# A change to a kernel

A Trainium2 kernel in raw Bass. Each change is traced through the code before it is run; then its result is given, and at the end why.

## The inputs

From the reference program:

~~~python
kernel_name = 'mk_conv_attn_hybrid_d2_conv_nhwc512_r2_369eb1'
~~~

The reference program's inputs, by name, type and shape:

~~~text
x: float32 [8, 32, 32, 256]
L0_conv_w_qkv: float32 [256, 768]
L0_conv_q_gamma: float32 [32]
L0_conv_q_beta: float32 [32]
L0_conv_k_gamma: float32 [32]
L0_conv_k_beta: float32 [32]
L1_attn_w_qkv: float32 [768, 256]
L1_attn_w_agg: float32 [256, 256]
L1_attn_b_agg: float32 [256]
L1_ffn_gate_weight: float32 [1, 256, 8]
L1_ffn_experts: float32 [8, 256, 256]
~~~

## The kernel

This version passes the check below. Parts that the changes do not touch are left out, as marked.

~~~python
import numpy as np
import concourse.bass as bass
from concourse import mybir
from contextlib import ExitStack
F32 = mybir.dt.float32
F32R = mybir.dt.float32r
I32 = mybir.dt.int32
U32 = mybir.dt.uint32
ALU = mybir.AluOpType
ACT = mybir.ActivationFunctionType
AX = mybir.AxisListType
P = 128
B = 8
N = 1024
C = 256
T = N // P
CH = C // P
H = 8
DH = C // H
HG = P // DH
G = H // HG
E = 8
M = N // E
GROUP = C // 32
BANK = 512
QB = 256
NQB = N // QB
BLOCK_UNITS = T
UNITS = G * NQB * BLOCK_UNITS
SINKHORN_ITERS = 8
LN_EPS = 1e-5
CLIP = 1e-6
PICKED = 3
MAX_ROW = 3 * DH
RSQRT_SEED = 0x5F3759DF
SAFE_SCORE = 64.0
def spread(steps, slots):
    weights = [x[1] if x[0] == "rest" else WORK[x[0]] for x in steps]
    total, done, out = sum(weights), 0.0, [[] for _ in range(slots)]
    for x, weight in zip(steps, weights):
        if x[0] != "rest":
            out[min(int(done * slots / total), slots - 1)].append(x)
        done += weight
    return out
def order(attend, front, store):
    store_part = {"agg", "store_stats", "store_rows", "z2T", "gate"}
    attend_part = {"resid"}
    rows0, rows1 = range(T // 2), range(T // 2, T)
    steps = [("agg", 0), ("agg", 1), ("agg", 2), ("xT", 0, 0), ("xT", 0, 1), ("agg", 3), ("xT", 1, 0), ("xT", 1, 1),
             ("store_stats", 0), ("agg", 4), ("x_stats",), ("agg", 5), ("gmean",), ("agg", 6), ("gvar",), ("agg", 7),
             ("store_rows", 0), ("store_rows", 1), ("z2T", 0), ("store_stats", 1), ("store_rows", 2), ("z2T", 1),
             ("store_rows", 3), ("z2T", 2), ("rest", 1.0), ("z2T", 3), ("rest", 1.0), ("xn", 0), ("rest", 1.0),
             ("qk0", 0), ("store_rows", 4), ("xn", 1), ("v0", 0), ("store_rows", 5), ("z2T", 4), ("qk0", 1),
             ("store_rows", 6), ("z2T", 5), ("v0", 1), ("store_rows", 7), ("z2T", 6), ("qk0", 2), ("z2T", 7),
             ("resid", 0), ("v0", 2), ("x_sum",), ("gate",), ("resid", 1), ("qk0", 3), ("resid", 2), ("v0", 3),
             ("head_stats", 0)]
    for t in rows1:
        steps += [("qk0", t), ("v0", t), ("resid", t - 1)]
        if t == T // 2:
            steps += [("head_scale", 0)]
    steps += [("resid", T - 1), ("head_stats", 1), ("sumv",), ("qT", 0, 0), ("rest", 1.0), ("qT", 1, 0),
              ("head_scale", 1), ("rest", 1.0), ("head_scale", 2), ("rest", 2.0),
              ("dots",), ("qT", 0, 1), ("qT", 1, 1), ("rest", 1.0), ("lin", 0), ("lin", 1), ("lin", 2), ("lin", 3),
              ("front_stats", 0), ("lin", 4), ("lin", 5), ("lin", 6), ("front_rows", 0), ("front_rows", 1), ("lin", 7),
              ("front_rows", 2), ("front_rows", 3), ("front_stats", 1), ("rest", 1.0), ("zT", 0, 0), ("zT", 1, 0),
              ("proj", 0, 0), ("front_rows", 4), ("proj", 1, 0), ("front_rows", 5), ("square", 0, 0),
              ("proj", 2, 0), ("front_rows", 6), ("norms", 0, 0),
              ("square", 1, 0), ("proj", 3, 0), ("front_rows", 7), ("norms", 1, 0), ("square", 2, 0), ("zT", 0, 1),
              ("zT", 1, 1), ("norms", 2, 0), ("square", 3, 0), ("proj", 0, 1), ("norms", 3, 0), ("proj", 1, 1),
              ("square", 0, 1), ("v", 0), ("norms", 0, 1), ("square", 1, 1), ("v", 1), ("norms", 1, 1),
              ("proj", 2, 1), ("v", 2), ("square", 2, 1), ("proj", 3, 1), ("norms", 2, 1), ("square", 3, 1), ("v", 3),
              ("rest", 1.0),
              ("norms", 3, 1), ("rest", 1.0), ("bound_rows",), ("rest", 3.0), ("bound",), ("rest", 4.0)]
    wanted = {"store": store, "attend": attend, "front": front, "rest": attend and front}
    part = {k: "store" for k in store_part} | {k: "attend" for k in attend_part} | {"rest": "rest"}
    return [x for x in steps if wanted[part.get(x[0], "front")]]
WORK = {"agg": 1.1, "store_stats": 0.5, "store_rows": 0.1, "z2T": 0.4, "gate": 1.8, "xT": 0.6, "x_stats": 0.4,
        "gmean": 0.3, "gvar": 0.3, "xn": 0.8, "x_sum": 0.2, "resid": 0.0, "qk0": 1.8,
        "v0": 0.9, "head_stats": 0.2, "head_scale": 0.8, "sumv": 0.9, "dots": 3.5, "qT": 0.5, "lin": 1.1,
        "front_stats": 0.5, "front_rows": 0.1, "zT": 0.5, "proj": 1.8, "v": 1.8, "square": 0.0, "norms": 0.5,
        "bound_rows": 0.5, "bound": 0.3}
BANKLESS = {"store_stats", "store_rows", "front_stats", "front_rows", "x_stats", "xn", "x_sum", "resid", "head_stats",
            "head_scale", "square", "bound_rows"}
def bank_uses(slots):
    return {s: k for k, s in enumerate(s for slot in slots for s in slot if s[0] not in BANKLESS)}
def hybrid_kernel(nc, x, w0, q_gamma, q_beta, k_gamma, k_beta, w1, wagg, bagg, wgate, wexp, out):
    tokens = nc.dram_tensor("tokens_scratch", (B * N, C), F32).ap()
    logits_d = nc.dram_tensor("logits_scratch", (B, P, T * E), F32).ap()
# ... lines 89 to 92 left out
    with ExitStack() as ctx:
        def sb(name, shape, dt=F32):
            return ctx.enter_context(nc.sbuf_tensor(name, shape, dt))
# ... lines 96 to 103 left out
        gate_w = sb("gate_w", [P, CH, E])
# ... lines 105 to 115 left out
def build_setup(nc, env):
    ident, ones, gn_mean, head_mask = env["ident"], env["ones"], env["gn_mean"], env["head_mask"]
    w0_sb, w1T, waggT, bias, gate_w, gb = (env[k] for k in ("w0_sb", "w1T", "waggT", "bias", "gate_w", "gb"))
    with ExitStack() as ctx:
        def sem(name):
            return ctx.enter_context(nc.semaphore(name))
        w1_nat = ctx.enter_context(nc.sbuf_tensor("w1_nat", [P, 6, C], F32))
        wagg_nat = ctx.enter_context(nc.sbuf_tensor("wagg_nat", [P, CH, C], F32))
        bagg_row = ctx.enter_context(nc.sbuf_tensor("bagg_row", [1, C], F32))
        head_sum = ctx.enter_context(nc.sbuf_tensor("head_sum", [P, CH, 2 * H], F32))
        turned = [ctx.enter_context(nc.psum_tensor(f"turned{i}", [P, BANK], F32)) for i in range(5)]
# ... lines 127 to 201 left out
def newton_rsqrt(dve, link, v, y, half):
    link(dve.tensor_scalar(y.bitcast(I32), v.bitcast(I32), -0.5, float(RSQRT_SEED), ALU.mult, ALU.add))
    for _ in range(3):
        link(dve.scalar_tensor_tensor(out=half, in0=y, scalar=-0.5, in1=y, op0=ALU.mult, op1=ALU.mult))
        link(dve.tensor_tensor(half, half, v, ALU.mult))
        link(dve.scalar_tensor_tensor(out=y, in0=half, scalar=1.5, in1=y, op0=ALU.add, op1=ALU.mult))
class Chain:
    def __init__(self, engine, done):
        self.engine, self.done, self.count = engine, done, 0
    def __call__(self, instruction):
        instruction.then_inc(self.done, 1)
        self.count += 1
        self.engine.wait_ge(self.done, self.count)
def rsqrt(pool, link, v, y, half):
    link(pool.tensor_scalar(y.bitcast(I32), v.bitcast(I32), -0.5, float(RSQRT_SEED), ALU.mult, ALU.add))
    for _ in range(3):
        link(pool.tensor_tensor(half, y, y, ALU.mult))
        link(pool.tensor_tensor(half, half, v, ALU.mult))
        link(pool.tensor_scalar(half, half, -0.5, 1.5, ALU.mult, ALU.add))
        link(pool.tensor_tensor(y, y, half, ALU.mult))
def build_attention(nc, ctx, env):
    def sb(name, shape, dt=F32):
        return ctx.enter_context(nc.sbuf_tensor(name, shape, dt))
# ... lines 225 to 227 left out
    lo = sb("lo", [P, 4, N])
# ... lines 229 to 234 left out
    resid = sb("resid", [P, T, C])
# ... lines 236 to 242 left out
    bound = sb("bound", [P, 8])
    shifted = sb("shifted", [1, 1], I32)
    squares = v_next[:, 0:4, :].rearrange("p (i a) n -> p i (a n)", i=2)
    qT = hi[:, 0:2, :]
    z2T = hi[:, 2:4, :]
    qk0 = lo[:, :, :].rearrange("p j n -> p (j n)").rearrange("p (t n) -> p t n", n=2 * C)
    dots_sb = sb("dots_sb", [P, CH, P])
    sumv_sb = sb("sumv_sb", [P, C])
    x_sum = sb("x_sum", [P, CH, P])
# ... lines 252 to 266 left out
    logits_sb = sb("logits_sb", [P, T * E])
    score_ps = [ctx.enter_context(nc.psum_tensor(f"scores{i}", [P, HG * QB], F32)) for i in range(2)]
    acc_ps = [ctx.enter_context(nc.psum_tensor(f"acc{i}", [P, BANK], F32)) for i in range(2)]
    shared_ps = [ctx.enter_context(nc.psum_tensor(f"shared{i}", [P, BANK], F32)) for i in range(2)]
    sems = {}
    def sem(name):
        if name not in sems:
            sems[name] = ctx.enter_context(nc.semaphore(name))
        return sems[name]
    zero_rows = resid[MAX_ROW:P, 0:T // 2, :].rearrange("p t n -> p (t n)")
    one_row = resid[MAX_ROW:MAX_ROW + 1, T // 2:T, :].rearrange("p t n -> p (t n)")
    names = ("x_loaded group_copied0 group_copied1 v_copied0 v_copied1 max_row_in0 max_row_in1 tokens_out "
             "logits_out full0 full1 read0 read1 scores_ready exp_done weighed mean_ready dev_ready "
             "channel_r_ready xn_ready x_sum_ready squared squares_summed head_v_ready head_r_ready "
             "head_scaled dots_ready z_ready hi_ready moments_ready row_r_ready pool_done stats_ready x_stats_ready z2_ready maxima_ready resid_ready dve_done stack_rows summed blocks_done acc_copied norm_squared "
             "bound_ready shift_known attn_ready recip_ready").split()
    sems = {n: ctx.enter_context(nc.semaphore(n)) for n in names}
    nums = sorted(s.num for s in sems.values())
    assert nums == list(range(nums[0], nums[-1] + 1))
    env = dict(env)
    env.update(locals())
    with nc.Block() as block:
        @block.vector
        def _(dve):
            dve.memset(zero_rows, 0.0).then_inc(sems["stack_rows"], 1)
            dve.memset(one_row, 1.0).then_inc(sems["stack_rows"], 1)
            dve.tensor_scalar(head_ones[:, :], env["head_mask"][:, 0, :], float(N), None, ALU.mult) \
               .then_inc(sems["stack_rows"], 1)
            dve.wait_ge(sems["stack_rows"], 3)
    def ended():
        nc.all_engine_barrier()
        nc.gpsimd.sem_clear(range(nums[0], nums[-1] + 1))
        nc.all_engine_barrier()
    def attended(b, **work):
# ... lines 301 to 304 left out
        build_batch(nc, env, b, attend=True, **work)
        ended()
        with nc.If(needs_shift > 0):
            with nc.Block() as block:
                @block.vector
                def _(dve):
                    dve.memset(query_stack[MAX_ROW:MAX_ROW + 1, :, :].bitcast(F32), 0.0) \
                       .then_inc(sems["stack_rows"], 1)
                    dve.wait_ge(sems["stack_rows"], 1)
                for engine in (block.sync, block.tensor, block.scalar, block.gpsimd):
                    @engine
                    def _(eng):
                        eng.wait_ge(sems["stack_rows"], 1)
            ended()
    ended()
# ... lines 320 to 327 left out
def copy_group(sp, env, g):
    hi, lo, query_stack, key_stack, s = (env[k] for k in ("hi", "lo", "query_stack", "key_stack", "sems"))
    for r in range(HG):
        h, src = HG * g + r, slice(DH * r, DH * (r + 1))
        for quarter, q_part, k_part in ((0, hi, hi), (1, hi, lo), (2, lo, hi)):
            dst = slice(DH * quarter, DH * (quarter + 1))
            sp.dma_start(query_stack[dst, h, :].bitcast(F32), q_part[src, 2 * g, :]) \
              .then_inc(s[f"group_copied{g}"], 16)
            sp.dma_start(key_stack[dst, h, :].bitcast(F32), k_part[src, 2 * g + 1, :]) \
              .then_inc(s[f"group_copied{g}"], 16)
STACK_DMAS = 6 * HG * 16
def build_shift(nc, env):
# ... lines 340 to 342 left out
    TILES = HG * T * 2
    USES = TILES + 1
    def full(eng, k):
        eng.wait_ge(s[f"full{k % 2}"], k // 2 + 1)
        return shared_ps[k % 2]
    with nc.Block() as block:
        @block.sync
        def _(sp):
            copy_group(sp, env, 1)
            for g in range(G):
                k = g * USES + TILES
                sp.wait_ge(s[f"read{k % 2}"], k // 2 + 1)
                sp.dma_start(query_stack[MAX_ROW:MAX_ROW + 1, HG * g:HG * (g + 1), :].bitcast(F32),
                             max_rows[:, :]).then_inc(s[f"max_row_in{g}"], 16)
                sp.wait_ge(s[f"max_row_in{g}"], 16)
# ... lines 358 to 376 left out
        def _(dve):
            for g in range(G):
                for n in range(USES):
                    k = g * USES + n
                    if n < TILES:
                        ps = full(dve, k)
                        dve.tensor_reduce(max2[:, n // 2, n % 2:n % 2 + 1], ps[:, :], AX.X, ALU.max) \
                           .then_inc(s[f"read{k % 2}"], 1)
                        continue
                    for j in (k - 2, k - 1):
                        dve.wait_ge(s[f"read{j % 2}"], j // 2 + 1)
                    dve.tensor_reduce(max1[:, :], max2[:, :, :], AX.X, ALU.max).then_inc(s["maxima_ready"], 1)
        @block.scalar
        def _(act):
            for g in range(G):
                k = g * USES + TILES
                if g:
                    act.wait_ge(s["max_row_in0"], 16)
                ps = full(act, k)
                act.activation(max_rows.bitcast(F32R), ps[0:HG * T, 0:P], ACT.Copy, scale=-1.0) \
                   .then_inc(s[f"read{k % 2}"], 1)
        @block.gpsimd
        def _(pool):
            for g in range(G):
                pool.wait_ge(s[f"max_row_in{g}"], 16)
def build_batch(nc, env, b, front=False, attend=False, store=False):
    s = env["sems"]
    nxt = b + 1 if attend else b
    steps = order(attend, front, store)
    dealt = (UNITS if front else 2 * T) if attend else 1
    slots = spread(steps, dealt) + [[]] * (UNITS - dealt if attend else 0)
# ... lines 408 to 410 left out
     prob_sum, acc_sb, head_ones, norm_sq, norm_max, bound, shifted, logits_sb, score_ps, acc_ps, shared_ps) = (env[k] for k in (
        "key_stack query_stack hi lo v_sb v_next x_sb chan rows lin_out resid attn_T probs squares "
        "qT z2T qk0 dots_sb sumv_sb x_sum bn6 bn_x mv mv_x small ss hr hh ln_v ln_r ln_h ln_b "
        "prob_sum acc_sb head_ones norm_sq norm_max bound shifted logits_sb score_ps acc_ps shared_ps").split())
    ident, ones, gn_mean, head_mask, w0_sb, w1T, waggT, bias, gate_w, gb = (env[k] for k in (
        "ident ones gn_mean head_mask w0_sb w1T waggT bias gate_w gb").split())
    squared_order = [x[1:] for x in steps if x[0] == "square"]
    late = int(store)
    def bank(step):
        k = use[step]
        return shared_ps[k % 2], k % 2, k // 2
    def await_full(eng, *step):
        ps, i, nth = bank(step)
        eng.wait_ge(s[f"full{i}"], nth + 1)
        return ps
    def read(instruction, *step):
        instruction.then_inc(s[f"read{bank(step)[1]}"], 1)
    def await_read(eng, *step):
        _, i, nth = bank(step)
        eng.wait_ge(s[f"read{i}"], nth + 1)
    def scale_heads(eng, quarter):
        for t in range(T // 4 * quarter, T // 4 * (quarter + 1)):
            view = qk0[:, t, :].rearrange("p (h d) -> p h d", d=DH)
            last = eng.tensor_tensor(view, view, hr[:, t, :].unsqueeze(2).to_broadcast([P, 2 * H, DH]), ALU.mult)
        return last
    with nc.Block() as block:
        @block.sync
        def _(sp):
            waits = []
            def copy_v(g):
                sp.dma_start(v_sb[:, :, P * g:P * (g + 1)], v_next[:, :, P * g:P * (g + 1)]) \
                  .then_inc(s[f"v_copied{g}"], 16)
                waits.append((f"v_copied{g}", 16))
            if front and attend:
                sp.dma_start(x_sb[:, :, :], env["x_v"][nxt, :, :, :]).then_inc(s["x_loaded"], 16)
                waits.append(("x_loaded", 16))
            if front and not attend:
                for target, source in ((key_stack[MAX_ROW:MAX_ROW + 1], env["one_row"]),
                                       (key_stack[MAX_ROW + 1:P], env["zero_rows"][1:P - MAX_ROW]),
                                       (query_stack[MAX_ROW:P], env["zero_rows"])):
                    sp.dma_start(target.bitcast(F32), source.unsqueeze(1).to_broadcast([source.shape[0], H, N])) \
                      .then_inc(s["stack_rows"], 16)
                waits.append(("stack_rows", 48))
            if attend:
                copy_group(sp, env, 1)
                waits.append(("group_copied1", STACK_DMAS))
                copy_v(1)
            if store:
                for h in range(2):
                    part = slice(T // 2 * h, T // 2 * (h + 1))
                    await_read(sp, "agg", part.stop - 2)
                    await_read(sp, "agg", part.stop - 1)
                    sp.dma_start(env["out_v"][b - 1, :, part, :], resid[:, part, :]).then_inc(s["tokens_out"], 16)
                    sp.dma_start(env["tok_v"][b - 1, :, part, :], resid[:, part, :]).then_inc(s["tokens_out"], 16)
                waits.append(("tokens_out", 64))
                await_read(sp, "gate")
                sp.dma_start(env["logits_d"][b - 1, :, :], logits_sb[:, :]).then_inc(s["logits_out"], 16)
                waits.append(("logits_out", 16))
            if front:
                if attend:
                    sp.wait_ge(s["weighed"], UNITS // 2)
                for h in range(2):
                    for j in range(2):
                        await_read(sp, "proj", j, h)
                copy_group(sp, env, 0)
                waits.append(("group_copied0", STACK_DMAS))
                await_read(sp, "v", T // 2 - 1)
                copy_v(0)
                sp.wait_ge(s["shift_known"], 1)
# ... lines 480 to 482 left out
        def _(pe):
            def scores(u):
                g, qb, kt = u // (NQB * T), u // T % NQB, u % T
                if u == UNITS // 2:
                    pe.wait_ge(s["group_copied1"], STACK_DMAS)
                if u >= 2:
                    pe.wait_ge(s["exp_done"], u - 1)
                for r in range(HG):
                    last = pe.matmul(score_ps[u % 2][:, QB * r:QB * (r + 1)],
                                     key_stack[:, HG * g + r, P * kt:P * (kt + 1)],
                                     query_stack[:, HG * g + r, QB * qb:QB * (qb + 1)], start=True, stop=True)
                last.then_inc(s["scores_ready"], 1)
            def weigh(u):
                g, blk, kt = u // (NQB * T), u // T, u % T
                if u == UNITS // 2:
                    pe.wait_ge(s["v_copied1"], 16)
                if kt == 0 and blk >= 2:
                    pe.wait_ge(s["acc_copied"], blk - 1)
                pe.wait_ge(s["exp_done"], u + 1)
                acc, p = acc_ps[blk % 2], probs[:, u % 3, :]
# ... lines 503 to 507 left out
                last.then_inc(s["weighed"], 1)
            def total(blk):
                pe.wait_ge(s["summed"], 2 * (T - 1) * (blk + 1))
                for r in range(HG):
                    last = pe.matmul(acc_ps[blk % 2][DH * r:DH * (r + 1), QB:2 * QB], ones[:, 0:DH],
                                     prob_sum[:, blk % 2, QB * r:QB * (r + 1)], start=False, stop=True,
                                     skip_group_check=True, tile_position=(0, DH * r))
                last.then_inc(s["blocks_done"], 1)
            def transposes(ps, *blocks):
                for j, m in enumerate(blocks):
                    last = pe.transpose(ps[:, P * j:P * (j + 1)], m, ident[:, :])
                return last
            def product(out, pairs):
                for j, (stationary, moving) in enumerate(pairs):
                    last = pe.matmul(out, stationary, moving, start=j == 0, stop=j == len(pairs) - 1)
                return last
            def step(st):
# ... lines 525 to 528 left out
                if nth:
                    pe.wait_ge(s[f"read{i}"], nth)
                tok = [slice(P * t, P * (t + 1)) for t in range(T)]
                half = [slice(P * c, P * (c + 1)) for c in range(CH)]
                if kind == "agg":
                    if at[0] == T - QB // P:
                        pe.wait_ge(s["attn_ready"], late)
                    last = product(ps[:, 0:C], [(attn_T[:, c, tok[at[0]]], waggT[:, c, :]) for c in range(CH)])
                elif kind == "z2T":
                    pe.wait_ge(s["z2_ready"], at[0] + 1)
                    last = transposes(ps, *(rows[:, at[0], half[c]] for c in range(CH)))
                elif kind == "gate":
                    for t in range(T - 2, T):
                        await_read(pe, "z2T", t)
                    for t in range(T):
                        last = product(ps[:, E * t:E * (t + 1)],
                                       [(z2T[:, c, tok[t]], gate_w[:, c, :]) for c in range(CH)])
                elif kind == "xT":
                    c, h = at
                    if attend:
                        pe.wait_ge(s["x_loaded"], 16)
                    last = transposes(ps, *(x_sb[:, 4 * h + j, half[c]] for j in range(4)))
                elif kind == "gmean":
# ... lines 552 to 561 left out
                                   [(chan[:, c, tok[at[0]]], w0_sb[:, c, 2 * C:3 * C]) for c in range(CH)])
                elif kind == "sumv":
                    pe.wait_ge(s["x_sum_ready"], 1)
                    last = product(ps[:, 0:C], [(x_sum[:, c, :], w0_sb[:, c, 2 * C:3 * C]) for c in range(CH)])
                elif kind == "dots":
                    pe.wait_ge(s["head_scaled"], 3)
                    await_read(pe, "v0", T - 1)
                    for c in range(CH):
                        last = product(ps[:, half[c]], [(qk0[:, t, C + P * c:C + P * (c + 1)], rows[:, t, half[c]])
                                                        for t in range(T)])
                elif kind == "qT":
                    c, h = at
                    pe.wait_ge(s["head_scaled"], 2 * h + 1)
                    last = transposes(ps, *(qk0[:, 4 * h + j, half[c]] for j in range(4)))
                elif kind == "lin":
                    for c in range(CH):
                        await_read(pe, "qT", c, at[0] // 4)
                    pe.wait_ge(s["dots_ready"], 1)
                    for c in range(CH):
                        last = product(ps[:, half[c]], [(qT[:, c, tok[at[0]]], dots_sb[:, c, :])])
                elif kind == "zT":
                    c, h = at
                    pe.wait_ge(s["z_ready"], T // 2 * (h + 1))
                    last = transposes(ps, *(rows[:, 4 * h + j, half[c]] for j in range(4)))
                elif kind == "proj":
                    j, h = at
                    w = C * (j % 2) + P * (j // 2)
                    await_read(pe, "zT", CH - 2, h)
                    await_read(pe, "zT", CH - 1, h)
                    last = product(ps[:, :], [(w1T[:, c, w:w + P], chan[:, c, BANK * h:BANK * (h + 1)])
                                              for c in range(CH)])
# ... lines 593 to 596 left out
                elif kind == "norms":
                    n = squared_order.index(tuple(at))
                    pe.wait_ge(s["norm_squared"], n + 1)
                    last = product(ps[:, :], [(head_ones[:, :], norm_sq[:, :])])
                elif kind == "bound":
# ... lines 602 to 621 left out
        def _(act):
            def layer_norm(src, t, before):
                act.wait_ge(s["row_r_ready"], before + t // (T // 2) + 1)
                return act.activation(rows[:, t, :], src[:, t, :], ACT.Identity,
                                      bias=ln_b[:, t:t + 1], scale=ln_r[:, t:t + 1])
            def step(st):
                kind, *at = st
                if kind == "store_rows":
                    layer_norm(resid, at[0], 0).then_inc(s["z2_ready"], 1)
                elif kind == "front_rows":
                    layer_norm(lin_out, at[0], 2 * late).then_inc(s["z_ready"], 1)
                if kind == "z2T":
                    ps = await_full(act, *st)
# ... lines 635 to 639 left out
                    c, h = at
                    ps = await_full(act, *st)
                    read(act.activation(chan[:, c, BANK * h:BANK * (h + 1)], ps[:, :], ACT.Copy), *st)
                elif kind == "qk0":
                    if at[0] == 0 and attend:
                        act.wait_ge(s["group_copied1"], STACK_DMAS)
                    ps = await_full(act, *st)
                    read(act.activation(qk0[:, at[0], :], ps[:, :], ACT.Copy), *st)
                elif kind == "v0":
                    ps = await_full(act, *st)
                    read(act.activation(rows[:, at[0], :], ps[:, 0:C], ACT.Copy), *st)
                elif kind == "qT":
                    c, h = at
                    ps = await_full(act, *st)
                    read(act.activation(qT[:, c, BANK * h:BANK * (h + 1)], ps[:, :], ACT.Identity,
                                        bias=gb[:, 1:2], scale=gb[:, 0:1]), *st)
                elif kind == "proj":
                    j, h = at
                    ps = await_full(act, *st)
                    act.activation(hi[:, j, BANK * h:BANK * (h + 1)].bitcast(F32R), ps[:, :], ACT.Copy) \
                       .then_inc(s["hi_ready"], 1)
                elif kind == "square":
                    j, h = at
                    n = squared_order.index(tuple(at))
                    act.wait_ge(s["hi_ready"], 4 * h + j + 1)
                    if n:
                        await_full(act, "norms", *squared_order[n - 1])
                    act.activation(norm_sq[:, :], hi[:, j, BANK * h:BANK * (h + 1)], ACT.Square) \
                       .then_inc(s["norm_squared"], 1)
                elif kind == "v":
                    ps = await_full(act, *st)
                    if at[0] == 0 and attend:
                        act.wait_ge(s["v_copied1"], 16)
                    read(act.activation(v_next[:, 2 * at[0]:2 * at[0] + 2, :],
                                        ps[:, :].rearrange("p (t n) -> p t n", t=2), ACT.Copy), *st)
            def copy_acc(blk):
                act.wait_ge(s["blocks_done"], blk + 1)
                if blk + late:
                    act.wait_ge(s["attn_ready"], blk + late)
                act.activation(acc_sb[:, :], acc_ps[blk % 2][:, :], ACT.Copy) \
                   .then_inc(s["acc_copied"], 1)
            for u, slot in enumerate(slots):
                if attend:
                    act.wait_ge(s["scores_ready"], u + 1)
                    if u >= 3:
                        act.wait_ge(s["weighed"], u - 2)
                        act.wait_ge(s["summed"], 2 * ((T - 1) * ((u - 3) // T) + max((u - 3) % T, 1)))
                    act.activation(probs[:, u % 3, :], score_ps[u % 2][:, :], ACT.Exp, scale=DH ** -0.5) \
                       .then_inc(s["exp_done"], 1)
# ... lines 689 to 695 left out
        def _(pool):
            link = Chain(pool, s["pool_done"])
            def divide(blk):
                g, qb = blk % (G * NQB) // NQB, blk % NQB
                pool.wait_ge(s["recip_ready"], blk + late + 1)
                if blk == 0 and store:
                    for t in range(T - 2, T):
                        await_read(pool, "agg", t)
                pool.tensor_tensor(attn_T[:, g, QB * qb:QB * (qb + 1)], acc_sb[:, 0:QB],
                                   acc_sb[:, QB:2 * QB], ALU.mult).then_inc(s["attn_ready"], 1)
            def negative_product(out, a, b):
                link(pool.tensor_tensor(out, a, b, ALU.mult))
                link(pool.tensor_scalar(out, out, -1.0, None, ALU.mult))
            def row_deviations(h, n):
                part = slice(T // 2 * h, T // 2 * (h + 1))
                pool.wait_ge(s["moments_ready"], n + 1)
                link(pool.tensor_scalar(ln_v[:, part], mv[:, part, 1], LN_EPS, None, ALU.add))
                rsqrt(pool, link, ln_v[:, part], ln_r[:, part], ln_h[:, part])
                negative_product(ln_b[:, part], mv[:, part, 0], ln_r[:, part])
                pool.sem_inc(s["row_r_ready"], 1)
            def step(st):
# ... lines 717 to 721 left out
                elif kind == "gvar":
                    await_read(pool, "gvar")
                    rsqrt(pool, link, small[:, 4, :], small[:, 5, :], small[:, 6, :])
                    pool.sem_inc(s["channel_r_ready"], 1)
                elif kind == "resid":
                    if at[0] == 0 and store:
                        pool.wait_ge(s["tokens_out"], 64)
                        pool.wait_ge(s["z2_ready"], T)
                    pool.tensor_tensor(resid[:, at[0], :], lin_out[:, at[0], :], bias[:, :], ALU.add) \
                        .then_inc(s["resid_ready"], 1)
                elif kind == "v0":
                    t = at[0]
                    await_read(pool, "qk0", t)
                    if t == 0 and attend:
                        pool.wait_ge(s["v_copied1"], 16)
                    if t >= 2:
                        pool.wait_ge(s["squares_summed"], t - 1)
                    pool.tensor_tensor(squares[:, t % 2, :], qk0[:, t, :], qk0[:, t, :], ALU.mult) \
                        .then_inc(s["squared"], 1)
                elif kind == "head_stats":
                    pool.wait_ge(s["head_v_ready"], at[0] + 1)
                    part = slice(T // 2 * at[0], T // 2 * (at[0] + 1))
                    rsqrt(pool, link, *(m[:, part, :].rearrange("p t h -> p (t h)") for m in (ss, hr, hh)))
                    pool.sem_inc(s["head_r_ready"], 1)
                elif kind == "head_scale" and at[0] == 0:
                    scale_heads(pool, 0)
                    scale_heads(pool, 1).then_inc(s["head_scaled"], 1)
            if late:
                divide(-1)
            for u, slot in enumerate(slots):
                for st in slot:
                    step(st)
                if attend and u > T and u % T == 4:
                    divide(u // T - 1)
        @block.vector
        def _(dve):
            link = Chain(dve, s["dve_done"])
            def statistics(src, t):
                dve.bn_stats(bn6[:, t, :], src[:, t, :]).then_inc(s["stats_ready"], 1)
            def add_tokens(st, target, source):
                kind, t = st
                ps = await_full(dve, *st)
                read(dve.tensor_tensor(target[:, t, :], ps[:, 0:C], source[:, t, :], ALU.add), *st)
                if t % (T // 2):
                    await_read(dve, kind, t - 1)
                    statistics(target, t - 1)
            def moments(kind, src, h, n):
                part = range(T // 2 * h, T // 2 * (h + 1))
                await_read(dve, kind, part.stop - 1)
                statistics(src, part.stop - 1)
                dve.wait_ge(s["stats_ready"], T // 2 * (n + 1))
                for t in part:
                    last = dve.bn_aggr(mv[:, t, :], bn6[:, t, :])
                last.then_inc(s["moments_ready"], 1)
            def step(st):
                kind, *at = st
                if kind == "agg":
                    add_tokens(st, resid, resid)
                elif kind == "store_stats":
                    moments("agg", resid, at[0], at[0])
                elif kind == "gate":
                    ps = await_full(dve, *st)
                    read(dve.tensor_scalar(logits_sb[:, :], ps[:, 0:T * E], CLIP, None, ALU.max), *st)
                elif kind == "xT":
                    c, h = at
                    await_read(dve, *st)
                    dve.bn_stats(bn_x[:, 2 * c + h, :], chan[:, c, BANK * h:BANK * (h + 1)]) \
                       .then_inc(s["x_stats_ready"], 1)
                elif kind == "x_stats":
                    dve.wait_ge(s["x_stats_ready"], 2 * CH)
                    for c in range(CH):
                        last = dve.bn_aggr(mv_x[:, c, :], bn_x[:, 2 * c:2 * c + 2, :].rearrange("p a b -> p (a b)"))
                    link(last)
                    dve.tensor_copy(small[:, 0, :], mv_x[:, :, 0]).then_inc(s["mean_ready"], 1)
                elif kind == "gmean":
                    ps = await_full(dve, *st)
                    read(dve.tensor_copy(small[:, 1, :], ps[:, 0:CH]), *st)
                    await_read(dve, *st)
                    link(dve.tensor_tensor(small[:, 2, :], small[:, 0, :], small[:, 1, :], ALU.subtract))
                    link(dve.tensor_tensor(small[:, 3, :], small[:, 2, :], small[:, 2, :], ALU.mult))
# ... lines 802 to 820 left out
                elif kind == "v0":
                    t = at[0]
                    dve.wait_ge(s["squared"], t + 1)
                    dve.tensor_reduce(ss[:, t, :], squares[:, t % 2, :].rearrange("p (h d) -> p h d", d=DH),
                                      AX.X, ALU.add).then_inc(s["squares_summed"], 1)
                elif kind == "head_stats":
                    part = slice(T // 2 * at[0], T // 2 * (at[0] + 1))
                    dve.wait_ge(s["squares_summed"], part.stop)
                    flat = ss[:, part, :].rearrange("p t h -> p (t h)")
                    dve.tensor_scalar(flat, flat, 1.0 / DH, LN_EPS, ALU.mult, ALU.add).then_inc(s["head_v_ready"], 1)
                elif kind == "head_scale" and at[0]:
                    dve.wait_ge(s["head_r_ready"], 2)
                    if at[0] == 1:
                        dve.wait_ge(s["head_scaled"], 1)
                    scale_heads(dve, at[0] + 1).then_inc(s["head_scaled"], 1)
                elif kind == "sumv":
                    ps = await_full(dve, *st)
                    read(dve.tensor_scalar(sumv_sb[:, :], ps[:, 0:C], gb[:, 3:4], None, ALU.mult), *st)
                elif kind == "dots":
                    await_read(dve, "sumv")
                    ps = await_full(dve, *st)
                    flat = dots_sb[:, :, :].rearrange("p c n -> p (c n)")
                    read(dve.scalar_tensor_tensor(out=flat, in0=ps[:, 0:C], scalar=gb[:, 2:3], in1=sumv_sb[:, :],
                                                  op0=ALU.mult, op1=ALU.add), *st)
                    await_read(dve, *st)
                    dve.tensor_tensor(flat, flat, head_mask[:, :, :].rearrange("p c n -> p (c n)"), ALU.mult) \
                       .then_inc(s["dots_ready"], 1)
                elif kind == "lin":
                    if at[0] == 0 and attend:
                        dve.wait_ge(s["resid_ready"], T)
                    add_tokens(st, lin_out, x_sb)
                elif kind == "front_stats":
                    moments("lin", lin_out, at[0], at[0] + 2 * late)
                elif kind == "proj":
                    j, h = at
                    part = slice(BANK * h, BANK * (h + 1))
                    ps = await_full(dve, *st)
                    dve.wait_ge(s["hi_ready"], 4 * h + j + 1)
                    read(dve.tensor_tensor(lo[:, j, part].bitcast(F32R), ps[:, :], hi[:, j, part], ALU.subtract), *st)
                elif kind == "norms":
# ... lines 861 to 863 left out
                elif kind == "bound_rows":
                    for j, h in squared_order[-2:]:
                        await_read(dve, "norms", j, h)
                    link(dve.tensor_reduce(bound[:, 1:5], norm_max[:, :, :], AX.X, ALU.max))
                    for g in range(G):
# ... lines 869 to 872 left out
                elif kind == "bound":
                    ps = await_full(dve, *st)
                    read(dve.tensor_reduce(bound[0:1, 7:8], ps[0:1, 0:P], AX.X, ALU.max), *st)
                    await_read(dve, *st)
                    dve.tensor_scalar(shifted[:, :], bound[0:1, 7:8], 0.99 * DH * SAFE_SCORE ** 2, None,
                                      ALU.is_gt).then_inc(s["shift_known"], 1)
            def invert(blk):
                if blk >= 0:
                    dve.wait_ge(s["acc_copied"], blk + 1)
                dve.reciprocal(acc_sb[:, QB:2 * QB], acc_sb[:, QB:2 * QB]).then_inc(s["recip_ready"], 1)
            def add_up(u):
# ... lines 884 to 906 left out
def build_experts(nc, ctx, env):
    def sb(name, shape, dt=F32):
        return ctx.enter_context(nc.sbuf_tensor(name, shape, dt))
    def ps(name, shape):
        return ctx.enter_context(nc.psum_tensor(name, shape, F32))
    ident, ones = env["ident"], env["ones"]
    tokens, out_rows = env["tokens"], env["out_rows"]
    BE = B * E
# ... lines 915 to 931 left out
    zT = sb("zT3", [P, 2, CH, P])
# ... lines 933 to 942 left out
    s = {n: ctx.enter_context(nc.semaphore(n + "_e")) for n in names}
    s["scattered"] = ctx.enter_context(nc.semaphore("scattered"))
    s["picked_in"] = [ctx.enter_context(nc.semaphore(f"picked_in{i}")) for i in range(PICKED)]
    def gather(pool, e, b):
        pool.indirect_dma_start(picked[:, e % PICKED, b, :], None, tokens[:, :],
                                bass.IndirectOffsetOnAxis(ap=slot_token[:, e, b:b + 1], axis=0)) \
            .then_inc(s["picked_in"][e % PICKED], 16)
    with nc.Block() as block:
        @block.sync
        def _(sp):
            sp.dma_start(gates[:, :, :, :].rearrange("p b t e -> p b (t e)"),
                         env["logits_d"].rearrange("b p n -> p b n")).then_inc(s["logits_in"], 16)
            sp.dma_start(w_sb[:, :, :, :], env["wexp"].rearrange("e (c p) o -> p e c o", p=P)).then_inc(s["w_in"], 16)
            sp.wait_ge(s["w_in"], 16)
# ... lines 957 to 974 left out
            def turn(n):
                pe.wait_ge(s["z_ready"], n + 1)
                if n >= 2:
                    pe.wait_ge(s["zT_read"], n - 1)
                for c in range(CH):
                    last = pe.transpose(zT_ps[n % 2][:, P * c:P * (c + 1)], z[:, n // B % 2, n % B, P * c:P * (c + 1)],
                                        ident[:, :])
                last.then_inc(s["zT_ready"], 1)
            def multiply(n):
                pe.wait_ge(s["zT_read"], n + 1)
                if n >= 2:
                    pe.wait_ge(s["result_ready"], n - 1)
                for c in range(CH):
                    last = pe.matmul(y_ps[n % 2][:, 0:C], zT[:, n % 2, c, :], w_sb[:, n // B, c, :],
                                     start=c == 0, stop=c == CH - 1)
                last.then_inc(s["y_ready"], 1)
# ... lines 991 to 1090 left out
        def _(act):
            for n in range(E * B):
                act.wait_ge(s["zT_ready"], n + 1)
                if n >= 2:
                    act.wait_ge(s["y_ready"], n - 1)
                act.activation(zT[:, n % 2, :, :].rearrange("p c n -> p (c n)"), zT_ps[n % 2][:, 0:C], ACT.Copy) \
                   .then_inc(s["zT_read"], 1)
_INS = ['x', 'L0_conv_w_qkv', 'L0_conv_q_gamma', 'L0_conv_q_beta', 'L0_conv_k_gamma', 'L0_conv_k_beta',
        'L1_attn_w_qkv', 'L1_attn_w_agg', 'L1_attn_b_agg', 'L1_ffn_gate_weight', 'L1_ffn_experts']
_OUTS = [((8, 32, 32, 256), 'float32')]
def kernel(**inputs):
# ... lines 1102 to 1107 left out
    for name in _INS:
        a = _np.ascontiguousarray(inputs[name])
        arrays[f"in_{name}_dram"] = a
        args.append(nc.dram_tensor(f"in_{name}_dram", a.shape, _mybir.dt.from_np(a.dtype), kind="ExternalInput").ap())
    for i, (shape, dtype) in enumerate(_OUTS):
        dt = _mybir.dt.from_np(_np.dtype(dtype))
        args.append(nc.dram_tensor(f"out_{i}_dram", shape, dt, kind="ExternalOutput").ap())
# ... lines 1115 to 1118 left out
~~~

## The check

Each version is built for the chip and then run in the instruction-level simulator with its race detector on. The run must end, and the outputs must be finite and agree with the reference within bounds. A version can fail by a data race, a semaphore race, a deadlock, NaN or inf, wrong values, a read of memory that it has not written, or a refusal by the build. The simulator fills memory that was never written with NaN and refuses most reads of bytes that still belong to an earlier tile.

## Change 1, to the kernel above

~~~diff
--- before.py
+++ after.py
@@ -35,46 +35,49 @@
 RSQRT_SEED = 0x5F3759DF
 SAFE_SCORE = 64.0
 def spread(steps, slots):
-    weights = [x[1] if x[0] == "rest" else WORK[x[0]] for x in steps]
-    total, done, out = sum(weights), 0.0, [[] for _ in range(slots)]
-    for x, weight in zip(steps, weights):
-        if x[0] != "rest":
-            out[min(int(done * slots / total), slots - 1)].append(x)
-        done += weight
+    rests = sum(x[1] for x in steps if x[0] == "rest")
+    share = sum(WORK[x[0]] for x in steps if x[0] != "rest") / (slots - rests)
+    done, out = 0.0, [[] for _ in range(slots)]
+    for x in steps:
+        if x[0] == "rest":
+            done += x[1]
+        else:
+            out[min(int(done + 1e-6), slots - 1)].append(x)
+            done += WORK[x[0]] / share
     return out
 def order(attend, front, store):
     store_part = {"agg", "store_stats", "store_rows", "z2T", "gate"}
     attend_part = {"resid"}
-    rows0, rows1 = range(T // 2), range(T // 2, T)
-    steps = [("agg", 0), ("agg", 1), ("agg", 2), ("xT", 0, 0), ("xT", 0, 1), ("agg", 3), ("xT", 1, 0), ("xT", 1, 1),
-             ("store_stats", 0), ("agg", 4), ("x_stats",), ("agg", 5), ("gmean",), ("agg", 6), ("gvar",), ("agg", 7),
-             ("store_rows", 0), ("store_rows", 1), ("z2T", 0), ("store_stats", 1), ("store_rows", 2), ("z2T", 1),
-             ("store_rows", 3), ("z2T", 2), ("rest", 1.0), ("z2T", 3), ("rest", 1.0), ("xn", 0), ("rest", 1.0),
-             ("qk0", 0), ("store_rows", 4), ("xn", 1), ("v0", 0), ("store_rows", 5), ("z2T", 4), ("qk0", 1),
-             ("store_rows", 6), ("z2T", 5), ("v0", 1), ("store_rows", 7), ("z2T", 6), ("qk0", 2), ("z2T", 7),
-             ("resid", 0), ("v0", 2), ("x_sum",), ("gate",), ("resid", 1), ("qk0", 3), ("resid", 2), ("v0", 3),
-             ("head_stats", 0)]
-    for t in rows1:
-        steps += [("qk0", t), ("v0", t), ("resid", t - 1)]
-        if t == T // 2:
-            steps += [("head_scale", 0)]
-    steps += [("resid", T - 1), ("head_stats", 1), ("sumv",), ("qT", 0, 0), ("rest", 1.0), ("qT", 1, 0),
-              ("head_scale", 1), ("rest", 1.0), ("head_scale", 2), ("rest", 2.0),
-              ("dots",), ("qT", 0, 1), ("qT", 1, 1), ("rest", 1.0), ("lin", 0), ("lin", 1), ("lin", 2), ("lin", 3),
-              ("front_stats", 0), ("lin", 4), ("lin", 5), ("lin", 6), ("front_rows", 0), ("front_rows", 1), ("lin", 7),
-              ("front_rows", 2), ("front_rows", 3), ("front_stats", 1), ("rest", 1.0), ("zT", 0, 0), ("zT", 1, 0),
+    steps = [("agg", 0), ("agg", 1), ("agg", 2), ("xT", 0, 0), ("agg", 3), ("xT", 0, 1), ("store_stats", 0),
+             ("xT", 1, 0), ("agg", 4), ("xT", 1, 1), ("agg", 5), ("x_stats",), ("agg", 6), ("gmean",), ("agg", 7),
+             ("store_rows", 0), ("gvar",), ("store_rows", 1), ("z2T", 0), ("store_stats", 1), ("store_rows", 2),
+             ("z2T", 1), ("store_rows", 3), ("z2T", 2), ("rest", 1), ("z2T", 3), ("gate", 0), ("rest", 1), ("xn", 0),
+             ("rest", 2), ("qk0", 0), ("store_rows", 4), ("xn", 1), ("gate", 1), ("v0", 0), ("store_rows", 5),
+             ("z2T", 4), ("gate", 2), ("qk0", 1), ("store_rows", 6), ("z2T", 5), ("gate", 3), ("v0", 1),
+             ("store_rows", 7), ("z2T", 6), ("gate", 4), ("qk0", 2), ("z2T", 7), ("gate", 5), ("x_sum",), ("v0", 2),
+             ("gate", 6), ("resid", 0), ("qk0", 3), ("gate", 7), ("resid", 1), ("v0", 3), ("head_stats", 0)]
+    for t in range(T // 2, T):
+        steps += [("qk0", t), ("resid", t - 2), ("v0", t)]
+        if t >= T - 2:
+            steps += [("head_scale", t - (T - 2))]
+    steps += [("head_stats", 1), ("resid", T - 2), ("resid", T - 1), ("sumv",), ("qT", 0, 0), ("qT", 1, 0), ("rest", 1),
+              ("head_scale", 2), ("head_scale", 3), ("rest", 3),
+              ("qT", 0, 1), ("qT", 1, 1), ("dots",), ("rest", 1), ("lin", 0), ("lin", 1), ("lin", 2), ("lin", 3),
+              ("front_stats", 0), ("lin", 4), ("lin", 5), ("lin", 6), ("lin", 7), ("rest", 1), ("front_stats", 1),
+              ("front_rows", 0), ("front_rows", 1), ("rest", 1), ("front_rows", 2), ("front_rows", 3), ("rest", 1),
+              ("zT", 0, 0), ("zT", 1, 0),
               ("proj", 0, 0), ("front_rows", 4), ("proj", 1, 0), ("front_rows", 5), ("square", 0, 0),
               ("proj", 2, 0), ("front_rows", 6), ("norms", 0, 0),
               ("square", 1, 0), ("proj", 3, 0), ("front_rows", 7), ("norms", 1, 0), ("square", 2, 0), ("zT", 0, 1),
               ("zT", 1, 1), ("norms", 2, 0), ("square", 3, 0), ("proj", 0, 1), ("norms", 3, 0), ("proj", 1, 1),
               ("square", 0, 1), ("v", 0), ("norms", 0, 1), ("square", 1, 1), ("v", 1), ("norms", 1, 1),
               ("proj", 2, 1), ("v", 2), ("square", 2, 1), ("proj", 3, 1), ("norms", 2, 1), ("square", 3, 1), ("v", 3),
-              ("rest", 1.0),
-              ("norms", 3, 1), ("rest", 1.0), ("bound_rows",), ("rest", 3.0), ("bound",), ("rest", 4.0)]
+              ("rest", 1),
+              ("norms", 3, 1), ("rest", 1), ("bound_rows",), ("rest", 2), ("bound",), ("rest", 2)]
     wanted = {"store": store, "attend": attend, "front": front, "rest": attend and front}
     part = {k: "store" for k in store_part} | {k: "attend" for k in attend_part} | {"rest": "rest"}
     return [x for x in steps if wanted[part.get(x[0], "front")]]
-WORK = {"agg": 1.1, "store_stats": 0.5, "store_rows": 0.1, "z2T": 0.4, "gate": 1.8, "xT": 0.6, "x_stats": 0.4,
+WORK = {"agg": 1.1, "store_stats": 0.5, "store_rows": 0.1, "z2T": 0.4, "gate": 0.4, "xT": 0.6, "x_stats": 0.4,
         "gmean": 0.3, "gvar": 0.3, "xn": 0.8, "x_sum": 0.2, "resid": 0.0, "qk0": 1.8,
         "v0": 0.9, "head_stats": 0.2, "head_scale": 0.8, "sumv": 0.9, "dots": 3.5, "qT": 0.5, "lin": 1.1,
         "front_stats": 0.5, "front_rows": 0.1, "zT": 0.5, "proj": 1.8, "v": 1.8, "square": 0.0, "norms": 0.5,
@@ -278,7 +281,7 @@
     names = ("x_loaded group_copied0 group_copied1 v_copied0 v_copied1 max_row_in0 max_row_in1 tokens_out "
              "logits_out full0 full1 read0 read1 scores_ready exp_done weighed mean_ready dev_ready "
              "channel_r_ready xn_ready x_sum_ready squared squares_summed head_v_ready head_r_ready "
-             "head_scaled dots_ready z_ready hi_ready moments_ready row_r_ready pool_done stats_ready x_stats_ready z2_ready maxima_ready resid_ready dve_done stack_rows summed blocks_done acc_copied norm_squared "
+             "head_scaled last_heads_scaled dots_ready z_ready hi_ready moments_ready row_r_ready pool_done stats_ready x_stats_ready z2_ready maxima_ready resid_ready dve_done stack_rows summed blocks_done acc_copied norm_squared "
              "bound_ready shift_known attn_ready recip_ready").split()
     sems = {n: ctx.enter_context(nc.semaphore(n)) for n in names}
     nums = sorted(s.num for s in sems.values())
@@ -430,6 +433,7 @@
         eng.wait_ge(s[f"read{i}"], nth + 1)
     def scale_heads(eng, quarter):
         for t in range(T // 4 * quarter, T // 4 * (quarter + 1)):
+            await_read(eng, "qk0", t)
             view = qk0[:, t, :].rearrange("p (h d) -> p h d", d=DH)
             last = eng.tensor_tensor(view, view, hr[:, t, :].unsqueeze(2).to_broadcast([P, 2 * H, DH]), ALU.mult)
         return last
@@ -463,7 +467,8 @@
                     sp.dma_start(env["out_v"][b - 1, :, part, :], resid[:, part, :]).then_inc(s["tokens_out"], 16)
                     sp.dma_start(env["tok_v"][b - 1, :, part, :], resid[:, part, :]).then_inc(s["tokens_out"], 16)
                 waits.append(("tokens_out", 64))
-                await_read(sp, "gate")
+                for t in range(T - 2, T):
+                    await_read(sp, "gate", t)
                 sp.dma_start(env["logits_d"][b - 1, :, :], logits_sb[:, :]).then_inc(s["logits_out"], 16)
                 waits.append(("logits_out", 16))
             if front:
@@ -538,11 +543,8 @@
                     pe.wait_ge(s["z2_ready"], at[0] + 1)
                     last = transposes(ps, *(rows[:, at[0], half[c]] for c in range(CH)))
                 elif kind == "gate":
-                    for t in range(T - 2, T):
-                        await_read(pe, "z2T", t)
-                    for t in range(T):
-                        last = product(ps[:, E * t:E * (t + 1)],
-                                       [(z2T[:, c, tok[t]], gate_w[:, c, :]) for c in range(CH)])
+                    await_read(pe, "z2T", at[0])
+                    last = product(ps[:, 0:E], [(z2T[:, c, tok[at[0]]], gate_w[:, c, :]) for c in range(CH)])
                 elif kind == "xT":
                     c, h = at
                     if attend:
@@ -565,13 +567,16 @@
                     last = product(ps[:, 0:C], [(x_sum[:, c, :], w0_sb[:, c, 2 * C:3 * C]) for c in range(CH)])
                 elif kind == "dots":
                     pe.wait_ge(s["head_scaled"], 3)
+                    pe.wait_ge(s["last_heads_scaled"], 1)
                     await_read(pe, "v0", T - 1)
                     for c in range(CH):
                         last = product(ps[:, half[c]], [(qk0[:, t, C + P * c:C + P * (c + 1)], rows[:, t, half[c]])
                                                         for t in range(T)])
                 elif kind == "qT":
                     c, h = at
-                    pe.wait_ge(s["head_scaled"], 2 * h + 1)
+                    pe.wait_ge(s["head_scaled"], h + 2)
+                    if h:
+                        pe.wait_ge(s["last_heads_scaled"], 1)
                     last = transposes(ps, *(qk0[:, 4 * h + j, half[c]] for j in range(4)))
                 elif kind == "lin":
                     for c in range(CH):
@@ -643,7 +648,11 @@
                 elif kind == "qk0":
                     if at[0] == 0 and attend:
                         act.wait_ge(s["group_copied1"], STACK_DMAS)
+                        act.wait_ge(s["v_copied1"], 16)
+                    if at[0] >= 2:
+                        act.wait_ge(s["squares_summed"], at[0] - 1)
                     ps = await_full(act, *st)
+                    act.activation(squares[:, at[0] % 2, :], ps[:, :], ACT.Square).then_inc(s["squared"], 1)
                     read(act.activation(qk0[:, at[0], :], ps[:, :], ACT.Copy), *st)
                 elif kind == "v0":
                     ps = await_full(act, *st)
@@ -729,23 +738,13 @@
                         pool.wait_ge(s["z2_ready"], T)
                     pool.tensor_tensor(resid[:, at[0], :], lin_out[:, at[0], :], bias[:, :], ALU.add) \
                         .then_inc(s["resid_ready"], 1)
-                elif kind == "v0":
-                    t = at[0]
-                    await_read(pool, "qk0", t)
-                    if t == 0 and attend:
-                        pool.wait_ge(s["v_copied1"], 16)
-                    if t >= 2:
-                        pool.wait_ge(s["squares_summed"], t - 1)
-                    pool.tensor_tensor(squares[:, t % 2, :], qk0[:, t, :], qk0[:, t, :], ALU.mult) \
-                        .then_inc(s["squared"], 1)
                 elif kind == "head_stats":
                     pool.wait_ge(s["head_v_ready"], at[0] + 1)
                     part = slice(T // 2 * at[0], T // 2 * (at[0] + 1))
                     rsqrt(pool, link, *(m[:, part, :].rearrange("p t h -> p (t h)") for m in (ss, hr, hh)))
                     pool.sem_inc(s["head_r_ready"], 1)
-                elif kind == "head_scale" and at[0] == 0:
-                    scale_heads(pool, 0)
-                    scale_heads(pool, 1).then_inc(s["head_scaled"], 1)
+                elif kind == "head_scale" and at[0] < 3:
+                    scale_heads(pool, at[0]).then_inc(s["head_scaled"], 1)
             if late:
                 divide(-1)
             for u, slot in enumerate(slots):
@@ -781,7 +780,8 @@
                     moments("agg", resid, at[0], at[0])
                 elif kind == "gate":
                     ps = await_full(dve, *st)
-                    read(dve.tensor_scalar(logits_sb[:, :], ps[:, 0:T * E], CLIP, None, ALU.max), *st)
+                    read(dve.tensor_scalar(logits_sb[:, E * at[0]:E * (at[0] + 1)], ps[:, 0:E], CLIP, None, ALU.max),
+                         *st)
                 elif kind == "xT":
                     c, h = at
                     await_read(dve, *st)
@@ -828,11 +828,9 @@
                     dve.wait_ge(s["squares_summed"], part.stop)
                     flat = ss[:, part, :].rearrange("p t h -> p (t h)")
                     dve.tensor_scalar(flat, flat, 1.0 / DH, LN_EPS, ALU.mult, ALU.add).then_inc(s["head_v_ready"], 1)
-                elif kind == "head_scale" and at[0]:
+                elif kind == "head_scale" and at[0] == 3:
                     dve.wait_ge(s["head_r_ready"], 2)
-                    if at[0] == 1:
-                        dve.wait_ge(s["head_scaled"], 1)
-                    scale_heads(dve, at[0] + 1).then_inc(s["head_scaled"], 1)
+                    scale_heads(dve, 3).then_inc(s["last_heads_scaled"], 1)
                 elif kind == "sumv":
                     ps = await_full(dve, *st)
                     read(dve.tensor_scalar(sumv_sb[:, :], ps[:, 0:C], gb[:, 3:4], None, ALU.mult), *st)
~~~

### Trace

1. Hunks in order.
- `spread`: rests now count in slots and work is shared over the rest.
- `order`: new positions, among others for `agg`, `xT`, `gate`, `x_sum`, `resid`, `head_scale`, `qT` and `front_rows`; `gate` is eight steps, `head_scale` four.
- `WORK`: gate 0.4.
- `names`: adds `last_heads_scaled`.
- `scale_heads`: adds `await_read(eng, "qk0", t)`.
- sync: waits for gates 6 and 7.
- PE: gate per tile into `ps[:, 0:E]`; `dots` and `qT` get new thresholds.
- Scalar `qk0`: a Square from PSUM into `squares`, with waits on `v_copied1` and `squares_summed`.
- Pool: squaring removed, scales quarters 0 to 2.
- Vector: gate writes 8 columns of `logits_sb`; scales quarter 3 only.

2. `spread`, attend with front and store: `UNITS` = 2·4·8 = 64. The rests are 1+1+2+1+3+1+1+1+1+1+1+2+2 = 18, leaving 46 slots. The work sums to 92.8, so `share` is 2.017. The last step, `bound`, starts just below 62, inside 64. For front alone or store alone, `order` drops the rests and `slots` is 1, so every step lands at index 0. For attend with store, 16 slots carry 17.0 of work. Division by zero would need attend alone; the call arguments lie in left-out lines.

3. Does `agg 7` still come before `divide(0)`, which waits for reads of agg 6 and 7 at u = 12? Work before it is 7.7 + 2.4 + 0.5 + 0.4 + 0.3 = 11.3, giving slot 5. In the 16-slot case it is 8.2/1.0625, slot 7. Both precede u = 12, so the pool does not wait on a later slot before `copy_acc(1)` needs `attn_ready`.

4. Statistics. `store_stats 0` stands after agg 3 and before agg 4. agg 1, 2 and 3 issue statistics 0, 1 and 2, and `moments` issues 3; the wait is 4. `store_stats 1` follows agg 7 with 8. For the front, `lin 0..3`, stats 0, `lin 4..7`, stats 1 give 12 and 16 with store. `front_rows 0` comes later than before and still waits on `row_r_ready`. All four rows of a half precede its `zT`, whose wait is `T // 2 * (h + 1)`.

5. Does any `v0 t` overwrite `rows[t]` before the transposition `z2T t` has read it? v0 0 follows z2T 3, v0 1 follows z2T 5, v0 2 follows z2T 7. Scalar's v0 write first takes `await_full` for that use, and PE issues z2T first; the Trainium skill states that matmuls start and complete in program order. The overwrite is ordered.

6. Gate. gate 0 follows z2T 3, gates 2 to 5 follow z2T 4 to 7 one at a time, and gates 6 and 7 come after z2T 7. `await_read(pe, "z2T", at[0])` covers exactly the tile read by `z2T[:, c, tok[at[0]]]`. Each gate is its own key in `bank_uses`, as `"gate"` is not in `BANKLESS`, so the bank alternation includes it. DVE writes `E*at[0]:E*(at[0]+1)`: columns 0–7, then 24–31 at tile 3, then 56–63, filling `T*E` = 64. The sync waits for the reads of 6 and 7; earlier gates are earlier on the DVE queue, which the skill describes as strict FIFO. The DMA thus sees all columns written. The region `hi[:, 2:4]` is next written by `proj`, whose Scalar copy awaits a later PE result than gate 7.

7. Square on Scalar. `squares` is the view of `v_next[:, 0:4, :]`, shape [P, 2, 512], matching `ps[:, :]`. For t = 0 with attend, Scalar waits `v_copied1` 16, so the outgoing copy has finished reading. For t = 2 it waits `squares_summed` 1, which is reduction 0 done, so slot 0 is free; for t = 7 it waits 6, reduction 5 done, so slot 1 is free. DVE waits `squared` t + 1 before reducing. Only Scalar now raises `squared`, only DVE `squares_summed`.

8. Could this make a cycle? qk0 t needs DVE's v0 t−2, which is earlier in the list for every t: v0 0 before qk0 2, v0 5 before qk0 7. DVE's v0 t−2 needs Scalar's qk0 t−2, earlier still. Intervening DVE gate steps need z2T copies that Scalar issues before them. No edge points forward in the list. `add_up` is left out.

9. PSUM of `qk0`: two Scalar reads, and the `read` increment is on the second, the Copy. Scalar is strict FIFO, so PE, which waits for `read{i}` before reusing that bank, follows both. DVE and Pool do not touch that bank meanwhile.

10. Waits removed with the Pool squaring: the qk0 read, `v_copied1` and `squares_summed`. Pool's later use of `qk0` is scaling, which now has `await_read(eng, "qk0", t)` per tile. Its use of `squares` is gone. The two others moved to Scalar. The later `v` write to `v_next` follows dots, whose chain goes through all reductions, `head_v_ready` and the scaling.

11. Scaling. head_scale 0 stands after v0 6 and head_scale 1 after v0 7, both past `head_stats 0`, whose chained `rsqrt` made `hr` for tiles 0–3 on Pool itself. Quarter 2 (tiles 4, 5) follows `head_stats 1` on Pool. Quarter 3 (tiles 6, 7) runs on DVE after `head_r_ready` 2. Pool reads the `hr` that it wrote itself, and `link` waits after each of those writes. DVE's dropped wait on `head_scaled` 1 guarded no shared tile: Pool has 0–5, DVE 6–7.

12. Thresholds. `qT` h = 0 reads tiles 0–3 and waits `head_scaled` 2, quarters 0 and 1. h = 1 reads tiles 4–7 and waits 3 plus `last_heads_scaled` 1. `dots` waits both. `head_scaled` is raised only by Pool, the new semaphore only by DVE, so no count can be met by a different engine's increment. Both are in the contiguous range that `ended` clears. `qT (0,0)` and `(1,0)` precede head_scale 2 in the list and need only 2, so no cycle arises.

13. `resid`: indices 0, 1, then t−2 = 2..5, then 6 and 7: eight increments before `lin 0` waits for T. resid 0 with store waits `tokens_out` 64 and `z2_ready` 8; store_rows 7 is earlier on Scalar and the sync's DMAs depend on aggs 2, 3, 6, 7 only. Its overwrite follows both of these readers.

14. `x_sum` moved ahead of v0 2; its body is in left-out lines. It stands after both `xn` and before `sumv`, which waits `x_sum_ready`. `chan` is not rewritten until `zT`. `gmean` and `gvar` keep their order behind all four `xT` and `x_stats`.

15. Operands: Square from PSUM to SBUF on Scalar and fp32 PSUM reads on DVE are legal; Pool touches only SBUF. One semaphore is added, no memory.

16. Weighing: no fault was reached. The riskiest new access is Scalar's Square into `v_next` storage, closed by `act.wait_ge(s["v_copied1"], 16)` and `act.wait_ge(s["squares_summed"], at[0] - 1)`. The remaining risk sits in left-out waits. The forecast is a pass.

Verdict before the run: it passes the check (chance of passing: 84 in 100).

### Result

The version passed the check.

## Why change 1 passed

A near version failed with a data race:

~~~text
RaceCondition: Single-core race (core 0)
READ(lo) without proper synchronization with prior op WRITE(lo) which is Activation instruction #15, but this READ is only synchronized with Activation instructions through #14.
Prior Instruction I-550 : ACT Activation out=[dt.float32@lo_set+1536:[[4096, 128], [1, 512]]] in=[dt.float32@shared0_set:[[512, 128], [1, 512]], 0, 1, 0] func=ActivationFunctionType.Copy  update:S[read0]++1
Current Instruction I-717 :  PL TensorTensor out=[dt.float32@lo_set+1536:[[4096, 128], [1, 512]]] in=[dt.float32@lo_set+1536:[[4096, 128], [1, 512]], dt.float32@hr_set+48:[[128, 128], [1, 16], [0, 32]]] op=AluOpType.mult  update:S[head_scaled]++1
~~~

From that version to this one:

~~~diff
--- before.py
+++ after.py
@@ -434,4 +434,5 @@
     def scale_heads(eng, quarter):
         for t in range(T // 4 * quarter, T // 4 * (quarter + 1)):
+            await_read(eng, "qk0", t)
             view = qk0[:, t, :].rearrange("p (h d) -> p h d", d=DH)
             last = eng.tensor_tensor(view, view, hr[:, t, :].unsqueeze(2).to_broadcast([P, 2 * H, DH]), ALU.mult)
~~~

The tight place is `scale_heads`, which rewrites `qk0` in place. For each tile Scalar now runs the Square first, and that instruction raises `squared`. The Copy that fills `qk0` comes after it and raises only `read`.

Pool reaches its first quarters through `head_v_ready`. DVE raises that after `squares_summed` 4, which follows `squared` 4, so this chain covers the Square of tile 3 and not the Copy behind it. Tiles 0 to 2 are covered, since their Copies stand ahead of that Square on Scalar.

The near version lacks only `await_read(eng, "qk0", t)`, and its message names this pair. `lo_set+1536` is 3·512 and `hr_set+48` is 3·16, both tile 3. The ACT Copy I-550 from `shared0` writes it, with `update:S[read0]++1`, and the PL multiply I-717 reads it, ordered only through Activation #14 where #15 is needed. #14 is likely the Square of tile 3. Tile 7 on DVE has no such gap by the code: DVE's earlier `sumv` step awaits a product that PE starts only after the `read` of `qk0` 7, the previous use of the same bank.

In the kernel before the change, Pool's squaring step had `await_read(pool, "qk0", t)` and read `qk0` itself, so `squared` stood for a finished Copy. The rule, that a read of what another engine's compute instruction wrote needs a chain of waits, or a barrier, reaching the writing instruction, a later compute instruction or a drain on its engine, agrees with the message.

On a chip. No chip run of this version is shown, and a pass in the simulator leaves that open.

The trace in hindsight. The forecast was right. Step 10 decided it: it lists the `qk0` read wait removed with Pool's squaring and names `await_read(eng, "qk0", t)` as its replacement. It does not say why the `head_v_ready` chain is too short, namely that the Square raises `squared` before the Copy of the same tile. Step 16 ranked the Square into `v_next` highest, while the near run shows the scaling read was the fragile one.

The 18 rests, 92.8 of work, slots 5 and 7, and the waits 12 and 16 recount correctly. Steps 2, 8 and 14 touch left-out lines, and the pass settles those doubts for the simulator.

To carry over. When a producer is split so that one instruction signals and a later one writes the buffer, check that each consumer of that buffer has a chain of waits, or a barrier, reaching the later instruction, a later compute instruction or a drain on its engine, especially for the last tile of a group.
